# A change to a kernel

A Trainium2 kernel in raw Bass. Each change is traced through the code before it is run; then its result is given, and at the end why.

## The inputs

From the reference program:

~~~python
kernel_name = 'mk_cond_resid_d2_seqx_r4_e851e7'
~~~

The reference program's inputs, by name, type and shape:

~~~text
x: float32 [32, 256, 256]
cond_1024: float32 [32, 256]
L0_cond_router_W: float32 [512, 8]
L0_cond_router_bias: float32 [8]
L0_cond_w1: float32 [256, 512]
L0_cond_w3: float32 [256, 512]
L0_cond_w2: float32 [512, 256]
L0_cond_W1e: float32 [8, 256, 256]
L0_cond_W2e: float32 [8, 256, 256]
L1_cond_W: float32 [256, 512]
L1_cond_b: float32 [256]
L1_cond_alpha: float32 [256]
~~~

## The kernel

This version passes the check below. Parts that the changes do not touch are left out, as marked.

~~~python
from contextlib import ExitStack
import concourse.bass as bass
from concourse import mybir
F32 = mybir.dt.float32
F16 = mybir.dt.float16
ALU = mybir.AluOpType
ACT = mybir.ActivationFunctionType
AX_X = mybir.AxisListType.X
P = 128
TOPK = 2
N_SHARED = 1
# ... lines 12 to 25 stand in the diff
PAD = -3.0e38
N_CONST = 27
def moe_gated_recurrence(nc, x, cond, router_w, router_b, w1, w3, w2, w1e, w2e, gate_w, gate_b, alpha, out):
    NB, T, C = x.shape
    E, _, HE = w1e.shape
    HS = w1.shape[1]
    SMALL = 7
    KC = C // P
    TT = P // NB
    NJ = 4
    TG = NJ * TT
    G = NJ * P
    NG = T // TG
    HALF = TG // 2
    STEP = KC * NB
    MID = HS // P
    assert KC == 2 and HE == 2 * P and MID == 4 and E == 8 and NG == 16
    assert sum(k == EXPERT for k, _ in UNITS) == E * HE // P
    WUP = 64.0
    UP = 0.5 * WUP
    WDN = 64.0
    MEAN = 0.5 / ((N_SHARED + TOPK) * WDN)
    x_in = x.rearrange("b (g j t) c -> g t b j c", j=NJ, t=TT)
    out_v = out.rearrange("b (g h j t) c -> g h t b j c", h=2, j=NJ // 2, t=TT)
    with ExitStack() as ctx:
        def sb(name, shape, dt=F32):
            return ctx.enter_context(nc.sbuf_tensor(name, shape, dt))
# ... lines 53 to 62 stand in the diff
        w2e_s = [sb(f"w2e_{h}", [P, E, KC, C], F16) for h in ("high", "low")]
        w13_s = [sb(f"w13_{h}", [P, 2, KC, HS], F16) for h in ("high", "low")]
        w2_s = [sb(f"w2_{h}", [P, MID, C], F16) for h in ("high", "low")]
        gw = sb("gw", [P, KC, 2 * C])
        gwt = [sb(f"gwt_{h}", [P, 2 * KC, C], F16) for h in ("high", "low")]
        rw = sb("rw", [P, 2 * KC, E])
        rwx = sb("rwx", [P, KC, E])
        gb_in = sb("gb_in", [2, C])
        gb_full = sb("gb_full", [2, C])
        gb_hi = sb("gb_hi", [2, C], F16)
        gb_lo = sb("gb_lo", [2, C], F16)
        gb_lo2 = sb("gb_lo2", [2, C], F16)
        gb = sb("gb", [2, C], F16)
        ones2 = sb("ones2", [2, HALF * NB], F16)
# ... lines 77 to 80 left out
        ident = sb("ident", [P, P])
        ident16 = sb("ident16", [P, P], F16)
        pick2 = sb("pick2", [16, E])
        pick = sb("pick", [16, E, P], F16)
        cond_in = sb("cond_in", [NB, C])
        cond_t = sb("cond_t", [P, KC, TT, NB])
        cond_lg = sb("cond_lg", [P, NJ, E])
        rbias = sb("rbias", [P, NJ, E])
        x_tok = sb("x_tok", [P, 2, NJ, C])
        xq = sb("xq", [P, 2, KC, G])
        xs = [sb(f"xs_{h}", [P, 2, KC, G], F16) for h in ("high", "low")]
        lg = sb("lg", [P, NJ, E])
        sg = sb("sg", [P, NJ, E])
        sel = sb("sel", [P, NJ, 16])
        top8 = sb("top8", [P, NJ, 8])
        seek = sb("seek", [P, NJ, 8])
        left = sb("left", [P, NJ, 16])
        fence = sb("fence", [P, 1])
        mask = sb("mask", [P, NJ, E])
        smask = sb("smask", [P, NJ, E])
        den = sb("den", [P, NJ])
        deps = sb("deps", [P, NJ])
        drec = sb("drec", [P, NJ])
# ... lines 104 to 110 left out
        combt = sb("combt", [16, G], F16)
        spread = sb("spread", [P, 2, E, G])
        NH, NR = 2, 4
        act32 = sb("act32", [P, NH, G])
        half32 = sb("half32", [P, G])
        prod32 = sb("prod32", [P, NH, G])
# ... lines 117 to 119 left out
        hist = sb("hist", [P, TG, KC, NB])
        hs = [sb(f"hs_{h}", [P, 2, KC, NB], F16) for h in ("high", "low")]
# ... lines 122 to 131 left out
        s_gw = sem("s_gw")
        s_stage = [sem(f"s_stage{i}") for i in range(NSTAGE)]
        s_ident = sem("s_ident")
# ... lines 135 to 137 left out
        s_turn0 = sem("s_turn0")
        s_gwhi = sem("s_gwhi")
        s_gwlo = sem("s_gwlo")
# ... lines 141 to 146 left out
        s_prod = sem("s_prod")
# ... lines 148 to 157 left out
        s_h = sem("s_h")
        s_hhi = sem("s_hhi")
        s_hlo = sem("s_hlo")
        s_hl = sem("s_hl")
        s_turnx = sem("s_turnx")
        s_xq = sem("s_xq")
        s_xhi = sem("s_xhi")
# ... lines 165 to 172 left out
        s_combt = sem("s_combt")
# ... lines 174 to 177 left out
        s_otok = sem("s_otok")
        s_out = [sem("s_out_first"), sem("s_out_second")]
        class Body:
            def __init__(self, g, n, loads=None):
# ... lines 182 to 184 left out
                self.tail = 1 <= n <= NG
                self.prep = n + 1 < NG
                self.late = 2 <= n <= NG + 1
            def there(self, what, part, n):
                if what == OUT:
# ... lines 190 to 207 stand in the diff
            elif what == OUT:
                eng.wait_ge(s_otok, g * 2 + part + 1)
            elif what == LOGITS:
                eng.wait_ge(s_lg, g + 1)
            elif what == TURN_G:
                eng.wait_ge(s_combt, g + 1)
            else:
                eng.wait_ge(s_spr, g * E + part + 1)
        ring_at, at = [], 0
# ... lines 217 to 229 stand in the diff
            if kind == "w1e":
                src, dst = w1e[i].rearrange("(k p) h -> p k h", p=P), [w[:, i] for w in w1e_s]
            elif kind == "w2e":
                src, dst = w2e[i].rearrange("(k p) h -> p k h", p=P), [w[:, i] for w in w2e_s]
            elif kind == "w13":
                src, dst = (w1, w3)[i].rearrange("(k p) h -> p k h", p=P), [w[:, i] for w in w13_s]
            else:
                src, dst = w2.rearrange("(k p) h -> p k h", p=P), [w[:, :, :] for w in w2_s]
            k, w = src.shape[1], src.shape[2]
            return src, [d.rearrange("p k h -> p (k h)") for d in dst], k, w
# ... lines 240 to 248 stand in the diff
            for n in range(NG - 1, NG + 2):
                body(Body(n, n))
        def bcast(ap):
            return ap[:].rearrange("p (j a) -> p j a", a=1).broadcast_to([P, NJ, E])
        def flat(ap):
            return ap.rearrange("p t k b -> p (t k b)")
        def flat3(ap):
            return ap.rearrange("p k b -> p (k b)")
# ... lines 257 to 266 stand in the diff
            def load_x(g, par):
                for t in range(TT):
                    sp.dma_start(x_tok[NB * t:NB * (t + 1), par, :, :], x_in[g, t]).then_inc(s_x[par], 16)
            def load_weight(n):
                src, _, k, w = conv_parts(CONV[n])
                if n >= NSTAGE:
                    sp.wait_ge(s_conv, n - NSTAGE + 1)
                sp.dma_start(stage[:, n % NSTAGE, 0:k * w].rearrange("p (k w) -> p k w", k=k),
                             src).then_inc(s_stage[n % NSTAGE], 16)
            def body(b):
                if b.prep:
                    if b.n >= 1:
                        sp.wait_ge(s_turnx, b.g * KC)
                    load_x(b.g + 1, (b.n + 1) % 2)
                for part, there, g in ((1, b.late, b.g - 2), (0, b.tail, b.g - 1)):
                    if there:
                        sp.wait_ge(s_otok, g * 2 + part + 1)
                        for t in range(TT):
                            sp.dma_start(out_v[g, part, t], o_tok[NB * t:NB * (t + 1), part, :, :]
                                         ).then_inc(s_out[part], 16)
# ... lines 287 to 304 stand in the diff
            for k in range(KC):
# ... lines 306 to 315 stand in the diff
                for s in range(TG):
                    pool.wait_ge(s_h, (b.g - 1) * TG + s + 1)
                    nc.gpsimd.tensor_tensor(hl[:, s % 2], hist[:, (s - 1) % TG], leak[:], ALU.mult
                                            ).then_inc(s_hl, 1)
            pool.wait_ge(s_const, N_CONST)
            run_bodies(pool, body)
        @block.scalar
        def _(act):
            nc.scalar.preload_act_table(ACT.Gelu)
            def act_turn_x(b, kc):
                g, par = b.g + 1, (b.n + 1) % 2
                act.wait_ge(s_turnx, g * KC + kc + 1)
# ... lines 328 to 336 stand in the diff
                    act.wait_ge(s_comb, b.g + 1)
                nc.scalar.activation(sg[:], lg[:], ACT.Sigmoid).then_inc(s_sg, 1)
                nc.scalar.preload_act_table(ACT.Gelu)
            def act_turn_g(b):
# ... lines 341 to 352 stand in the diff
                act.wait_ge(s_turno, g * 2 + part + 1)
# ... lines 354 to 360 stand in the diff
                if kind == EXPERT:
                    n = n_exp[u] - 1
                    if n >= NH:
# ... lines 364 to 376 stand in the diff
                act.wait_ge(s_prod, g * NU + u + 1)
                if b.n - back > 0 or u >= NR:
                    act.wait_ge(s_down, g * NU + u - NR + 1)
                nc.scalar.activation(hid[0][:, u % NR], prod32[:, u % NH], ACT.Copy).then_inc(s_hi, 1)
            def act_z(b):
                act.wait_ge(s_z, b.g * KC)
                nc.scalar.activation(flat(zs[0][:]), flat(zq[:, (b.n - 1) % 2]), ACT.Copy
                                     ).then_inc(s_zhi, 1)
            def act_gate(b, s):
                r = b.g - 1
                act.wait_ge(s_step, r * TG + s + 1)
                nc.scalar.activation(th[:, s % 2].rearrange("p k b -> p (k b)"), gate_sums(s), ACT.Tanh,
                                     scale=0.5 / UP).then_inc(s_th, 1)
            def act_h(b, s):
                r = b.g - 1
                act.wait_ge(s_pre, r * TG + s + 1)
                if b.n > 1 and s in (0, HALF):
                    act.wait_ge(s_och, r * 2 if s else r * 2 - 1)
                src = flat3(pre[:, s % 2])
                nc.scalar.activation(flat3(hist[:, s]), src, ACT.Tanh).then_inc(s_h, 1)
                nc.scalar.activation(flat3(hs[0][:, s % 2]), src, ACT.Tanh).then_inc(s_hhi, 1)
            def spare_use(b, u):
                use = {TURN_X: act_turn_x, TURN_G: lambda b, _: act_turn_g(b), SPREAD: act_spread, OUT: act_out,
                       LOGITS: lambda b, _: None}
                for what, part, slot in SPARE:
                    if slot == u and b.there(what, part, b.n):
                        use[what](b, part)
            def body(b):
# ... lines 405 to 410 stand in the diff
                        act_high(b, 0, u - 1)
                    elif u == 0 and b.tail:
                        act_high(b, 1, NU - 1)
                    if rec:
# ... lines 415 to 417 left out
                    if u == 2 and b.tail:
                        act_z(b)
                    if u == SIGMOID_SLOT and b.prep:
                        act_sigmoid(b)
                    spare_use(b, u)
            def conv(n):
                _, dst, k, w = conv_parts(CONV[n])
                act.wait_ge(s_stage[n % NSTAGE], 16 * (n // NSTAGE + 1))
                nc.scalar.activation(dst[0], stage[:, n % NSTAGE, 0:k * w], ACT.Copy, scale=WUP
                                     ).then_inc(s_convhi, 1)
            act.wait_ge(s_condt, 1)
# ... lines 429 to 449 stand in the diff
            def link(ins):
                done[0] += 1
                ins.then_inc(s_const, 1)
                dve.wait_ge(s_const, done[0])
            def low_x(b, kc):
                g, par = b.g + 1, (b.n + 1) % 2
                dve.wait_ge(s_xhi, g * KC + kc + 1)
                dve.tensor_tensor(xs[1][:, par, kc, :], xq[:, par, kc, :], xs[0][:, par, kc, :],
                                  ALU.subtract).then_inc(s_xlo, 1)
            def logits(b):
                g = b.g + 1
# ... lines 461 to 467 stand in the diff
                g = b.g + 1
                def step(n, *ins):
                    if first <= n <= last:
                        if n > 0:
# ... lines 472 to 482 left out
                step(0, lambda: dve.tensor_tensor(sel[:, :, 0:E], sg[:], rbias[:], ALU.add))
                step(1, lambda: dve.memset(fence[:], 0.0), *[(lambda j=j: dve.max(top8[:, j], sel[:, j, 0:E])) for j in range(NJ)])
                step(2, lambda: dve.tensor_copy(seek[:, :, 0:TOPK], top8[:, :, 0:TOPK]))
                step(3, lambda: dve.memset(fence[:], 0.0), *[(lambda j=j: dve.match_replace(left[:, j], seek[:, j], sel[:, j], TAKEN))
                          for j in range(NJ)])
                step(4, lambda: dve.tensor_tensor(mask[:], left[:, :, 0:E], sel[:, :, 0:E], ALU.not_equal))
                step(5, lambda: dve.tensor_tensor(smask[:], mask[:], sg[:], ALU.mult))
# ... lines 490 to 492 left out
                step(8, lambda: dve.reciprocal(drec[:], deps[:]),
                     lambda: dve.tensor_scalar(alt[:], okay[:], -1.0 / TOPK, 1.0 / TOPK, ALU.mult, ALU.add))
                step(9, lambda: dve.tensor_tensor(part_b[:], mask[:], bcast(alt), ALU.mult),
                     lambda: dve.tensor_tensor(okrec[:], drec[:], okay[:], ALU.mult))
                step(10, lambda: gates_end(g))
            def gates_end(g):
                dve.tensor_tensor(part_a[:], smask[:], bcast(okrec), ALU.mult).then_inc(s_gates, 1)
# ... lines 500 to 504 left out
                return dve.tensor_tensor(comb16[:, :, 1, :], comb[:], comb16[:, :, 0, :], ALU.subtract)
            def product(b, u):
                kind, m = UNITS[u]
                if b.n > 0 or u >= NH:
                    dve.wait_ge(s_lo, b.g * NU + u - NH + 1)
                    dve.wait_ge(s_hi, b.g * NU + u - NH + 1)
                if kind == EXPERT:
                    n = n_exp[u] - 1
                    dve.wait_ge(s_gelu, b.g * NE + n + 1)
                    if m == 0:
                        dve.wait_ge(s_spr, b.g * E + E)
                    dve.tensor_tensor(prod32[:, u % NH], act32[:, n % NH], spread[:, b.n % 2, m // 2, :],
                                      ALU.mult).then_inc(s_prod, 1)
                else:
# ... lines 519 to 529 stand in the diff
                if b.n - back > 0 or u >= NR:
                    dve.wait_ge(s_down, g * NU + u - NR + 1)
                dve.tensor_tensor(hid[1][:, u % NR], prod32[:, u % NH], hid[0][:, u % NR], ALU.subtract
                                  ).then_inc(s_lo, 1)
            def residual(b):
                par = (b.n - 1) % 2
# ... lines 536 to 538 left out
                for kc in range(KC):
                    dve.scalar_tensor_tensor(zq[:, par, :, kc, :],
                                             y_ps[kc][:].rearrange("p (t b) -> p t b", b=NB), MEAN,
                                             xq[:, par, kc, :].rearrange("p (t b) -> p t b", b=NB),
                                             ALU.mult, ALU.add).then_inc(s_z, 1)
            def low_z(b):
                dve.wait_ge(s_zhi, b.g)
                dve.tensor_tensor(flat(zs[1][:]), flat(zq[:, (b.n - 1) % 2]), flat(zs[0][:]), ALU.subtract
                                  ).then_inc(s_zlo, 1)
            def rec_pre(b, s):
                r = b.g - 1
                z = zq[:, (b.n - 1) % 2, s]
                dve.wait_ge(s_th, r * TG + s + 1)
                dve.scalar_tensor_tensor(flat3(gz[:]), flat3(th[:, s % 2]), 1.0, flat3(z), ALU.add, ALU.mult
                                         ).then_inc(s_gz, 1)
                dve.wait_ge(s_gz, r * TG + s + 1)
                dve.wait_ge(s_hl, r * TG + s + 1)
                dve.tensor_tensor(flat3(pre[:, s % 2]), flat3(gz[:]), flat3(hl[:, s % 2]), ALU.add
                                  ).then_inc(s_pre, 1)
            def rec_low(b, s):
                r = b.g - 1
                dve.wait_ge(s_hhi, r * TG + s + 2)
                dve.tensor_tensor(flat3(hs[1][:, s % 2]), flat3(hist[:, s]), flat3(hs[0][:, s % 2]),
                                  ALU.subtract).then_inc(s_hlo, 1)
            def out_channels(b, part):
                g = b.g - 1 - part
                par = (b.n - 1 - part) % 2
                if part == 1 or b.n > 1:
                    dve.wait_ge(s_turno, g * 2 + part)
                if part == 1:
                    dve.wait_ge(s_h, (g + 1) * TG + 1)
                else:
                    dve.wait_ge(s_h, g * TG + HALF + 1)
                for kc in range(KC):
                    ins = dve.scalar_tensor_tensor(o_ch[:, kc], zq[:, par, part * HALF:(part + 1) * HALF, kc, :],
                                                   2.0, hist[:, part * HALF:(part + 1) * HALF, kc, :],
                                                   ALU.mult, ALU.add)
                ins.then_inc(s_och, 1)
            def body(b):
# ... lines 578 to 585 stand in the diff
                        low(b, 0, u - 1)
                    elif u == 0 and b.tail:
                        low(b, 1, NU - 1)
                    if rec:
                        rec_low(b, s)
                    if u == 2 and b.tail:
                        residual(b)
                    if u == 3 and b.tail:
# ... lines 594 to 599 stand in the diff
                                low_x(b, part)
                        if u == SIGMOID_SLOT:
                            logits(b)
                        if u == ROUTE_SLOT:
# ... lines 604 to 606 left out
                    if u == REC_SLOT + HALF and b.tail:
                        out_channels(b, 0)
            def conv(n):
                _, dst, k, w = conv_parts(CONV[n])
                dve.wait_ge(s_convhi, n + 1)
                dve.scalar_tensor_tensor(dst[1], stage[:, n % NSTAGE, 0:k * w], WUP, dst[0],
                                         ALU.mult, ALU.subtract).then_inc(s_conv, 1)
# ... lines 614 to 617 left out
            dve.wait_ge(s_ident, 2)
            link(dve.tensor_copy(ident16[:], ident[:]))
            link(dve.tensor_tensor(pick2[:], ident[0:16, 0:E], ident[0:16, E:2 * E], ALU.add))
            for e in range(E):
                link(dve.tensor_scalar(pick[:, e, :], ones[0:16, :], pick2[:, e:e + 1], None, ALU.mult))
            dve.wait_ge(s_clg_ps, 1)
            for t in range(TT):
                ins = dve.tensor_copy(cond_t[:, :, t, :], bank[0][:, 0:STEP].rearrange("p (k b) -> p k b", k=KC))
# ... lines 626 to 628 left out
            link(dve.tensor_scalar(rwx[:], rw[:, 0:KC, :], 2.0, None, ALU.mult))
            dve.wait_ge(s_clg_ps, 2)
            link(dve.tensor_copy(cond_lg[:, 0, :], bank[1][:, 0:E]))
            for j in range(1, NJ):
                link(dve.tensor_copy(cond_lg[:, j, :], cond_lg[:, 0, :]))
            link(dve.tensor_scalar(al1[:], al[:], -1.0, 1.0, ALU.mult, ALU.add))
            for kc in range(KC):
                link(dve.tensor_scalar(leak[:, kc, :], ones[:, 0:NB], al1[:, kc:kc + 1], None, ALU.mult))
            link(dve.tensor_scalar(gb_full[:], gb_in[:], UP, None, ALU.mult))
            link(dve.tensor_copy(gb_hi[:], gb_full[:]))
            link(dve.tensor_tensor(gb_lo[:], gb_full[:], gb_hi[:], ALU.subtract))
            link(dve.tensor_scalar(gb_lo2[:], gb_lo[:], ident[0:2, 1:2], None, ALU.mult))
            link(dve.scalar_tensor_tensor(gb[:], gb_hi[:], ident[0:2, 0:1], gb_lo2[:], ALU.mult, ALU.add))
            assert done[0] == N_CONST
            prologue = Body(-1, -1)
# ... lines 644 to 663 stand in the diff
                last, n = None, len(chunks) * 3
                for i, k in enumerate(chunks):
                    for j, (a, c) in enumerate(((0, 0), (1, 0), (0, 1))):
                        last = pe.matmul(out_ap, w(a, k), mov(c, k), start=start and i == 0 and j == 0,
                                         stop=stop and i * 3 + j == n - 1, skip_group_check=True)
                return last
            def up(b, u):
                kind, m = UNITS[u]
# ... lines 672 to 678 stand in the diff
                    if b.n - back < 0:
                        return
                    v = max(i for i in range(NU) if ring_at[i] <= before)
                    if UNITS[v][0] == EXPERT:
                        pe.wait_ge(s_gelu, (b.g - back) * NE + n_exp[v])
                    elif before == ring_at[v] + 1:
                        pe.wait_ge(s_prod, (b.g - back) * NU + v + 1)
                    else:
                        pe.wait_ge(s_su, (b.g - back) * NS + n_sha[v])
                mov = lambda c, k: xs[c][:, par, k, :]
                if u == 0:
                    pe.wait_ge(s_xlo, b.g * KC + KC)
                if kind == EXPERT:
# ... lines 692 to 704 stand in the diff
                kind, m = UNITS[u]
                g = b.g - back
                e, h = m // 2, m % 2
                conv_ready(pe, b.n - back, ("w2e", e) if kind == EXPERT else ("w2", 0))
                if u == 0 and b.n - back > 0:
                    pe.wait_ge(s_z, g * KC)
                pe.wait_ge(s_lo, g * NU + u + 1)
                for kc in range(KC):
                    cols = slice(kc * P, (kc + 1) * P)
                    last = pairs(y_ps[kc][:],
                                 lambda a, k: (w2e_s[a][:, e, h, cols] if kind == EXPERT else w2_s[a][:, m, cols]),
                                 lambda c, k: hid[c][:, u % NR], u == 0, u == NU - 1, [0])
                last.then_inc(s_down, 1)
            def gate_fill(b):
                pe.wait_ge(s_zlo, b.g)
                for hf in range(2):
                    if b.n > 1:
                        pe.wait_ge(s_th, (b.g - 1) * TG if hf else (b.g - 1) * TG - HALF)
                    for jc in range(KC):
                        cols = slice(jc * P, (jc + 1) * P)
                        dst = gate_ps[hf][:].rearrange("p (t k b) -> p t k b", k=KC, b=NB)[:, :, jc, :]
                        pe.matmul(dst, gb[:, cols], ones2[:].rearrange("p (t b) -> p t b", b=NB),
                                  start=jc == 0, stop=False, skip_group_check=True)
                        pairs(dst, lambda a, k: gwt[a][:, KC + k, cols],
                              lambda c, k: zs[c][:, hf * HALF:(hf + 1) * HALF, k, :], False, False, range(KC))
            def gate_step(b, s):
                r = b.g - 1
                for c, weights, ready in ((0, (0, 1), s_hhi), (1, (0,), s_hlo)):
                    pe.wait_ge(ready, r * TG + s + 1)
                    for jc in range(KC):
                        for a in weights:
                            for k in range(KC):
                                last = pe.matmul(gate_sums(s)[:, jc * NB:(jc + 1) * NB], gwt[a][:, k, jc * P:(jc + 1) * P],
                                                 hs[c][:, (s - 1) % 2, k, :], start=False, stop=False,
                                                 skip_group_check=True)
                last.then_inc(s_step, 1)
            def spare_use(b, pos):
# ... lines 742 to 748 stand in the diff
                    if part == 0:
                        pe.wait_ge(s_x[par], b.loads * (16 * TT))
                    for j in range(NJ):
                        last = pe.transpose(ps[:, j * P:(j + 1) * P], x_tok[:, par, j, part * P:(part + 1) * P],
                                            ident[:])
                    last.then_inc(s_turnx, 1)
                elif what == LOGITS:
                    g, par = b.g + 1, (b.n + 1) % 2
                    pe.wait_ge(s_xq, g * KC + KC)
                    for j in range(NJ):
                        for k in range(KC):
                            last = pe.matmul(ps[:, j * E:(j + 1) * E], xq[:, par, k, j * P:(j + 1) * P],
                                             rwx[:, k, :], start=k == 0, stop=k == KC - 1)
# ... lines 762 to 768 stand in the diff
                    last.then_inc(s_turng, 1)
                elif what == SPREAD:
                    pe.wait_ge(s_combt, b.g + 2)
                    pe.matmul(ps[:], pick[:, part, :], combt[:], start=True, stop=True).then_inc(s_sprps, 1)
                else:
                    g = b.g - 1 - part
                    pe.wait_ge(s_och, g * 2 + part + 1)
                    for j in range(NJ // 2):
                        for kc in range(KC):
                            last = pe.transpose(ps[:, j * C + kc * P:j * C + (kc + 1) * P],
                                                o_ch[:, kc, j * TT:(j + 1) * TT, :].rearrange("p t b -> p (t b)"),
                                                ident[:])
                    last.then_inc(s_turno, 1)
            def body(b):
# ... lines 783 to 790 stand in the diff
                    if u < DOWN_LAG:
                        if b.tail:
# ... lines 793 to 798 stand in the diff
            pe.wait_ge(s_ident, 2)
            pe.wait_ge(s_cond, 16)
            for k in range(KC):
                last = pe.transpose(bank[0][:, k * NB:(k + 1) * NB], cond_in[:, k * P:(k + 1) * P],
                                    ident[0:NB, 0:NB])
            last.then_inc(s_clg_ps, 1)
            prologue = Body(-1, -1)
            PROLOGUE = [p for p, u in enumerate(SPARE) if u[0] != OUT]
# ... lines 807 to 810 left out
            for k in range(KC):
                last = pe.matmul(bank[1][:, 0:E], cond_t[:, k].rearrange("p t b -> p (t b)"), rw[:, KC + k, :],
                                 start=k == 0, stop=k == KC - 1)
            last.then_inc(s_clg_ps, 1)
# ... lines 815 to 831 stand in the diff
def kernel(**inputs):
    import numpy as _np
    import concourse.bacc as _bacc
    from concourse import mybir as _mybir
# ... lines 836 to 838 left out
    for name in _INS:
        a = _np.ascontiguousarray(inputs[name])
        arrays[f"in_{name}_dram"] = a
        args.append(nc.dram_tensor(f"in_{name}_dram", a.shape, _mybir.dt.from_np(a.dtype), kind="ExternalInput").ap())
    for i, (shape, dtype) in enumerate(_OUTS):
        dt = _mybir.dt.from_np(_np.dtype(dtype))
        args.append(nc.dram_tensor(f"out_{i}_dram", shape, dt, kind="ExternalOutput").ap())
# ... lines 846 to 849 left out
~~~

## The check

Each version is built for the chip and then run in the instruction-level simulator with its race detector on. The run must end, and the outputs must be finite and agree with the reference within bounds. A version can fail by a data race, a semaphore race, a deadlock, NaN or inf, wrong values, a read of memory that it has not written, or a refusal by the build. The simulator fills memory that was never written with NaN and refuses most reads of bytes that still belong to an earlier tile. The race detector takes semaphore waits and drains, with what follows from them, as order. Queue order serves between TensorE's matmuls and transposes, except in the row-tile case below; on another engine it does not order a compute instruction's write after an earlier compute instruction's read, whatever the distance. It also counts as data races, when nothing orders them, two engines on one PSUM bank and 32-partition quadrant, reads included; two matmuls from different row tiles of one tiling mode into one bank and quadrant; and two Pool instructions in which different Q7 cores both read or both write the same 16 partitions, the cores being counted from each operand's start partition. A wait on an engine's compute instruction covers its earlier compute instructions. Most reads of SBUF or PSUM bytes last written under another tensor's name are refused, padding included.

## Change 1, to the kernel above

~~~diff
--- before.py
+++ after.py
@@ -12,14 +12,14 @@
 EXPERT, SHARED = "expert", "shared"
 UNITS = []
 for _n in range(4):
-    UNITS += [(EXPERT, 4 * _n + _m) for _m in range(4)] + [(SHARED, _n)]
+    UNITS += [(EXPERT, 4 * _n), (EXPERT, 4 * _n + 1), (SHARED, _n), (EXPERT, 4 * _n + 2), (EXPERT, 4 * _n + 3)]
 NU = len(UNITS)
 DOWN_LAG = 2
 REC_SLOT = 4
 TURN_X, OUT, LOGITS, TURN_G, SPREAD = "turn_x", "out", "logits", "turn_g", "spread"
-SPARE = [(OUT, 1, 1), (TURN_X, 0, 3), (TURN_X, 1, 4), (LOGITS, 0, 6), (TURN_G, 0, 11),
-         (SPREAD, 0, 12), (SPREAD, 1, 13), (OUT, 0, 14), (SPREAD, 2, 14), (SPREAD, 3, 15),
-         (SPREAD, 4, 16), (SPREAD, 5, 17), (SPREAD, 6, 18), (SPREAD, 7, 19)]
+SPARE = [(OUT, 1, 2), (TURN_X, 0, 3), (TURN_X, 1, 4), (LOGITS, 0, 6), (TURN_G, 0, 11),
+         (SPREAD, 0, 12), (SPREAD, 1, 13), (OUT, 0, 14), (SPREAD, 2, 15), (SPREAD, 3, 16),
+         (SPREAD, 4, 17), (SPREAD, 5, 18), (SPREAD, 6, 19), (SPREAD, 7, 19)]
 SIGMOID_SLOT = 7
 ROUTE_SLOT = 8
 TAKEN = 3.0e38
@@ -53,10 +53,11 @@
         def sem(name):
             return ctx.enter_context(nc.semaphore(name))
         bank = [ctx.enter_context(nc.psum_tensor(f"bank{i}", [P, 512], F32)) for i in range(8)]
-        up_ps = bank[0:2]
-        y_ps = bank[2:4]
-        gate_ps = bank[4:6]
-        spare = bank[6:8]
+        RING = 3
+        up_ps = bank[0:RING]
+        y_ps = bank[3:5]
+        gate_ps = bank[5:7]
+        spare = bank[7]
         NSTAGE = 4
         stage = sb("stage", [P, NSTAGE, 1024])
         w1e_s = [sb(f"w1e_{h}", [P, E, KC, HE], F16) for h in ("high", "low")]
@@ -190,18 +191,15 @@
                     return (1 <= n <= NG) if part == 0 else (2 <= n <= NG + 1)
                 return 0 <= n + 1 < NG
         def released(eng, body, pos):
-            p, back = pos - 2, 0
-            while True:
+            p, back = pos - 1, 0
+            while p < 0 or not body.there(*SPARE[p][0:2], body.n - back):
+                p -= 1
                 if p < 0:
                     p += len(SPARE)
                     back += 1
-                n = body.n - back
-                if n < -1:
+                if body.n - back < -1:
                     return
-                what, part, _ = SPARE[p]
-                if body.there(what, part, n):
-                    break
-                p -= 2
+            what, part, _ = SPARE[p]
             g = (body.g - back - 1 - part) if what == OUT else (body.g - back + 1)
             if what == TURN_X:
                 eng.wait_ge(s_xhi, g * KC + part + 1)
@@ -217,13 +215,17 @@
         for kind, _ in UNITS:
             ring_at.append(at)
             at += 1 if kind == EXPERT else 2
-        assert at % 2 == 0
+        assert at % RING == 0
         n_exp = [sum(k == EXPERT for k, _ in UNITS[:u + 1]) for u in range(NU)]
         n_sha = [sum(k == SHARED for k, _ in UNITS[:u + 1]) for u in range(NU)]
         NE, NS = n_exp[-1], n_sha[-1]
-        CONV = [("w1e", 0), ("w2e", 0), ("w1e", 1), ("w2e", 1), ("w13", 0), ("w13", 1), ("w2", 0)]
-        for e in range(2, E):
-            CONV += [("w1e", e), ("w2e", e)]
+        CONV, CONV_SLOT = [], []
+        for u, (kind, m) in enumerate(UNITS):
+            keys = [("w1e", m // 2), ("w2e", m // 2)] if kind == EXPERT else [("w13", 0), ("w13", 1), ("w2", 0)]
+            for key in keys:
+                if key not in CONV:
+                    CONV.append(key)
+                    CONV_SLOT.append(max(u - 3, -1))
         CONV_AT = {key: n for n, key in enumerate(CONV)}
         def conv_parts(key):
             kind, i = key
@@ -240,9 +242,11 @@
         def conv_ready(eng, n, key):
             if n == 0:
                 eng.wait_ge(s_conv, CONV_AT[key] + 1)
-        def run_bodies(eng, body):
+        def run_bodies(eng, body, after_first=lambda: None):
             for n in range(3):
                 body(Body(n, n))
+                if n == 0:
+                    after_first()
             with eng.Fori(1, NG // 2 - 1) as i:
                 body(Body(i * 2 + 1, 3, i + 2))
                 body(Body(i * 2 + 2, 4, i + 2))
@@ -257,10 +261,7 @@
         def gate_sums(s):
             at_col = (s % HALF) * STEP
             return gate_ps[s // HALF][:, at_col:at_col + STEP]
-        def gate_view(pos):
-            return spare[pos % 2][0:16, 0:G // 2].bitcast(F16)
-        def spare_at(what, part=0):
-            return [p for p, u in enumerate(SPARE) if u[:2] == (what, part)][0]
+        gate_view = spare[0:16, 0:G // 2].bitcast(F16)
         block = ctx.enter_context(nc.Block())
         @block.sync
         def _(sp):
@@ -287,18 +288,18 @@
             sp.dma_start(cond_in[:], cond).then_inc(s_cond, 16)
             load_x(0, 0)
             sp.dma_start(rw[:], router_w.rearrange("(k p) e -> p k e", p=P)).then_inc(s_rw, 16)
-            for n in range(NSTAGE):
-                load_weight(n)
-            for n in range(NSTAGE, 7):
+            for n in range(len(CONV)):
                 load_weight(n)
             sp.dma_start(gw[:], gate_w.rearrange("(k p) c -> p k c", p=P)).then_inc(s_gw, 16)
-            for n in range(7, len(CONV)):
-                load_weight(n)
             run_bodies(sp, body)
             for part in range(2):
                 sp.wait_ge(s_out[part], 16 * TT * NG)
         @block.gpsimd
         def _(pool):
+            nc.gpsimd.memset(ident[:], 0.0).then_inc(s_ident, 1)
+            pool.wait_ge(s_ident, 1)
+            nc.gpsimd.affine_select(out=ident[:], in_=ident[:], compare_op=ALU.not_equal, fill=1.0,
+                                    base=0, pattern=[[-1, P]], channel_multiplier=1).then_inc(s_ident, 1)
             for i in range(NJ):
                 pool.dma_start(rbias[:, i, :], router_b.rearrange("(a e) -> a e", a=1).broadcast_to([P, E])
                                ).then_inc(s_small, 16)
@@ -306,10 +307,6 @@
                 pool.dma_start(al[:, k:k + 1], alpha.rearrange("(k p a) -> k p a", p=P, a=1)[k]).then_inc(s_small, 16)
             pool.dma_start(gb_in[:], gate_b.rearrange("(a c) -> a c", a=1).broadcast_to([2, C])
                            ).then_inc(s_small, 16)
-            nc.gpsimd.memset(ident[:], 0.0).then_inc(s_ident, 1)
-            pool.wait_ge(s_ident, 1)
-            nc.gpsimd.affine_select(out=ident[:], in_=ident[:], compare_op=ALU.not_equal, fill=1.0,
-                                    base=0, pattern=[[-1, P]], channel_multiplier=1).then_inc(s_ident, 1)
             def body(b):
                 if not b.tail:
                     return
@@ -328,9 +325,8 @@
                 if b.n >= 1:
                     act.wait_ge(s_z, (g - 1) * KC)
                     act.wait_ge(s_up, (g - 1) * NU)
-                ps = spare[spare_at(TURN_X, kc) % 2]
-                nc.scalar.activation(xq[:, par, kc, :], ps[:], ACT.Copy, scale=0.5).then_inc(s_xq, 1)
-                nc.scalar.activation(xs[0][:, par, kc, :], ps[:], ACT.Copy, scale=0.5).then_inc(s_xhi, 1)
+                nc.scalar.activation(xq[:, par, kc, :], spare[:], ACT.Copy, scale=0.5).then_inc(s_xq, 1)
+                nc.scalar.activation(xs[0][:, par, kc, :], spare[:], ACT.Copy, scale=0.5).then_inc(s_xhi, 1)
             def act_sigmoid(b):
                 act.wait_ge(s_lg, b.g + 2)
                 if b.n >= 0:
@@ -341,12 +337,12 @@
                 act.wait_ge(s_turng, b.g + 2)
                 if b.n >= 0:
                     act.wait_ge(s_sprps, (b.g + 1) * E)
-                nc.scalar.activation(combt[:], gate_view(spare_at(TURN_G)), ACT.Copy).then_inc(s_combt, 1)
+                nc.scalar.activation(combt[:], gate_view, ACT.Copy).then_inc(s_combt, 1)
             def act_spread(b, e):
                 act.wait_ge(s_sprps, (b.g + 1) * E + e + 1)
                 if b.n >= 1:
                     act.wait_ge(s_prod, b.g * NU)
-                nc.scalar.activation(spread[:, (b.n + 1) % 2, e, :], spare[spare_at(SPREAD, e) % 2][:],
+                nc.scalar.activation(spread[:, (b.n + 1) % 2, e, :], spare[:],
                                      ACT.Copy).then_inc(s_spr, 1)
             def act_out(b, part):
                 g = b.g - 1 - part
@@ -354,7 +350,7 @@
                 if b.n - 1 - part >= 1:
                     act.wait_ge(s_out[part], 16 * TT * g)
                 nc.scalar.activation(o_tok[:, part].rearrange("p j c -> p (j c)"),
-                                     spare[spare_at(OUT, part) % 2][:], ACT.Copy).then_inc(s_otok, 1)
+                                     spare[:], ACT.Copy).then_inc(s_otok, 1)
             def act_unit(b, u):
                 kind, m = UNITS[u]
                 act.wait_ge(s_up, b.g * NU + u + 1)
@@ -364,13 +360,13 @@
                         act.wait_ge(s_prod, b.g * NU + n_exp.index(n - NH + 1) + 1)
                     elif b.n > 0:
                         act.wait_ge(s_prod, (b.g - 1) * NU + n_exp.index(NE + n - NH + 1) + 1)
-                    nc.scalar.activation(act32[:, n % NH], up_ps[ring_at[u] % 2][:], ACT.Gelu,
+                    nc.scalar.activation(act32[:, n % NH], up_ps[ring_at[u] % RING][:], ACT.Gelu,
                                          scale=1.0 / UP).then_inc(s_gelu, 1)
                 else:
                     n = n_sha[u] - 1
                     if b.n > 0 or n >= 1:
                         act.wait_ge(s_su, b.g * NS + n)
-                    nc.scalar.activation(half32[:], up_ps[ring_at[u] % 2][:], ACT.Tanh,
+                    nc.scalar.activation(half32[:], up_ps[ring_at[u] % RING][:], ACT.Tanh,
                                          scale=0.5 / UP).then_inc(s_tanh, 1)
             def act_high(b, back, u):
                 g = b.g - back
@@ -405,6 +401,9 @@
                 for u in range(NU):
                     s = u - REC_SLOT
                     rec = b.tail and 0 <= s < TG
+                    for n in range(len(CONV)):
+                        if b.n == 0 and CONV_SLOT[n] == u:
+                            conv(n)
                     if rec:
                         act_gate(b, s)
                     if u > 0 and b.units:
@@ -429,21 +428,21 @@
             prologue = Body(-1, -1)
             act_turn_x(prologue, 0)
             act_turn_x(prologue, 1)
-            for n in range(4):
-                conv(n)
             act_sigmoid(prologue)
+            for n in range(len(CONV)):
+                if CONV_SLOT[n] < 0:
+                    conv(n)
             act_turn_g(prologue)
             for e in range(E):
                 act_spread(prologue, e)
-            for n in range(4, len(CONV)):
-                conv(n)
-            for i in range(2):
-                act.wait_ge(s_turn0, i + 1)
-                nc.scalar.activation(flat3(gwt[0][:, KC * i:KC * i + KC]), gate_ps[i][:], ACT.Copy,
-                                     scale=(UP, WUP)[i]).then_inc(s_gwhi, 1)
-            nc.scalar.activation(hist[:, TG - 1], cond_t[:, :, 0, :], ACT.Copy).then_inc(s_h, 1)
-            nc.scalar.activation(hs[0][:, 1], cond_t[:, :, 0, :], ACT.Copy).then_inc(s_hhi, 1)
-            run_bodies(act, body)
+            def recurrence_setup():
+                for i in range(2):
+                    act.wait_ge(s_turn0, i + 1)
+                    nc.scalar.activation(flat3(gwt[0][:, KC * i:KC * i + KC]), gate_ps[i][:], ACT.Copy,
+                                         scale=(UP, WUP)[i]).then_inc(s_gwhi, 1)
+                nc.scalar.activation(hist[:, TG - 1], cond_t[:, :, 0, :], ACT.Copy).then_inc(s_h, 1)
+                nc.scalar.activation(hs[0][:, 1], cond_t[:, :, 0, :], ACT.Copy).then_inc(s_hhi, 1)
+            run_bodies(act, body, recurrence_setup)
         @block.vector
         def _(dve):
             done = [0]
@@ -461,7 +460,7 @@
                 dve.wait_ge(s_lgps, g + 1)
                 if b.n >= 0:
                     dve.wait_ge(s_sg, g)
-                dve.tensor_tensor(lg[:], spare[spare_at(LOGITS) % 2][:, 0:NJ * E].rearrange(
+                dve.tensor_tensor(lg[:], spare[:, 0:NJ * E].rearrange(
                     "p (j e) -> p j e", j=NJ), cond_lg[:], ALU.add).then_inc(s_lg, 1)
             R_STEPS = 10
             def route(b, first, last):
@@ -519,11 +518,11 @@
                     n = n_sha[u] - 1
                     r = ring_at[u]
                     dve.wait_ge(s_tanh, b.g * NS + n + 1)
-                    dve.scalar_tensor_tensor(prod32[:, u % NH], half32[:], 1.0, up_ps[r % 2][:],
+                    dve.scalar_tensor_tensor(prod32[:, u % NH], half32[:], 1.0, up_ps[r % RING][:],
                                              ALU.add, ALU.mult).then_inc(s_su, 1)
                     dve.wait_ge(s_su, b.g * NS + n + 1)
                     dve.scalar_tensor_tensor(prod32[:, u % NH], prod32[:, u % NH], 0.5 / (UP * UP),
-                                             up_ps[(r + 1) % 2][:], ALU.mult, ALU.mult).then_inc(s_prod, 1)
+                                             up_ps[(r + 1) % RING][:], ALU.mult, ALU.mult).then_inc(s_prod, 1)
             def low(b, back, u):
                 g = b.g - back
                 dve.wait_ge(s_hi, g * NU + u + 1)
@@ -578,8 +577,9 @@
                 for u in range(NU):
                     s = u - REC_SLOT
                     rec = b.tail and 0 <= s < TG
-                    if u == 0 and b.late:
-                        out_channels(b, 1)
+                    for n in range(len(CONV)):
+                        if b.n == 0 and CONV_SLOT[n] == u:
+                            conv(n)
                     if rec:
                         rec_pre(b, s)
                     if u > 0 and b.units:
@@ -594,6 +594,8 @@
                         low_z(b)
                     if b.units:
                         product(b, u)
+                    if u == 1 and b.late:
+                        out_channels(b, 1)
                     if b.prep:
                         for what, part, slot in SPARE:
                             if what == TURN_X and slot == u:
@@ -644,20 +646,20 @@
             low_x(prologue, 0)
             low_x(prologue, 1)
             logits(prologue)
-            for n in range(4):
-                conv(n)
+            for n in range(len(CONV)):
+                if CONV_SLOT[n] < 0:
+                    conv(n)
             route(prologue, 0, R_STEPS)
-            for n in range(4, len(CONV)):
-                conv(n)
-            for i in range(2):
-                dve.wait_ge(s_gwhi, i + 1)
-                dve.scalar_tensor_tensor(flat3(gwt[1][:, KC * i:KC * i + KC]), gate_ps[i][:], (UP, WUP)[i],
-                                         flat3(gwt[0][:, KC * i:KC * i + KC]), ALU.mult, ALU.subtract
-                                         ).then_inc(s_gwlo, 1)
-            dve.wait_ge(s_hhi, 1)
-            dve.tensor_tensor(flat3(hs[1][:, 1]), flat3(hist[:, TG - 1]), flat3(hs[0][:, 1]),
-                              ALU.subtract).then_inc(s_hlo, 1)
-            run_bodies(dve, body)
+            def recurrence_setup():
+                for i in range(2):
+                    dve.wait_ge(s_gwhi, i + 1)
+                    dve.scalar_tensor_tensor(flat3(gwt[1][:, KC * i:KC * i + KC]), gate_ps[i][:], (UP, WUP)[i],
+                                             flat3(gwt[0][:, KC * i:KC * i + KC]), ALU.mult, ALU.subtract
+                                             ).then_inc(s_gwlo, 1)
+                dve.wait_ge(s_hhi, 1)
+                dve.tensor_tensor(flat3(hs[1][:, 1]), flat3(hist[:, TG - 1]), flat3(hs[0][:, 1]),
+                                  ALU.subtract).then_inc(s_hlo, 1)
+            run_bodies(dve, body, recurrence_setup)
         @block.tensor
         def _(pe):
             def pairs(out_ap, w, mov, start, stop, chunks):
@@ -672,7 +674,7 @@
                 par = b.n % 2
                 r = ring_at[u]
                 def free(slot):
-                    before = slot - 2
+                    before = slot - RING
                     back = 0
                     if before < 0:
                         before, back = before + at, 1
@@ -692,13 +694,13 @@
                     e, h = m // 2, m % 2
                     conv_ready(pe, b.n, ("w1e", e))
                     free(r)
-                    pairs(up_ps[r % 2][:], lambda a, k: w1e_s[a][:, e, k, h * P:(h + 1) * P], mov,
+                    pairs(up_ps[r % RING][:], lambda a, k: w1e_s[a][:, e, k, h * P:(h + 1) * P], mov,
                           True, True, range(KC)).then_inc(s_up, 1)
                 else:
                     for i in range(2):
                         conv_ready(pe, b.n, ("w13", i))
                         free(r + i)
-                        last = pairs(up_ps[(r + i) % 2][:], lambda a, k: w13_s[a][:, i, k, m * P:(m + 1) * P],
+                        last = pairs(up_ps[(r + i) % RING][:], lambda a, k: w13_s[a][:, i, k, m * P:(m + 1) * P],
                                      mov, True, True, range(KC))
                     last.then_inc(s_up, 1)
             def down(b, back, u):
@@ -742,7 +744,7 @@
                 what, part, _ = SPARE[pos]
                 if not b.there(what, part, b.n):
                     return
-                ps = spare[pos % 2]
+                ps = spare
                 released(pe, b, pos)
                 if what == TURN_X:
                     g, par = b.g + 1, (b.n + 1) % 2
@@ -762,7 +764,7 @@
                     last.then_inc(s_lgps, 1)
                 elif what == TURN_G:
                     pe.wait_ge(s_comb, b.g + 2)
-                    view = gate_view(pos)
+                    view = gate_view
                     for j in range(NJ):
                         last = pe.transpose(view[:, j * P:(j + 1) * P],
                                             comb16[:, j].rearrange("p a e -> p (a e)"), ident16[:])
@@ -783,8 +785,6 @@
                 for u in range(NU):
                     if b.units:
                         up(b, u)
-                    if u == 3 and b.tail:
-                        gate_fill(b)
                     s = u - REC_SLOT
                     if b.tail and 0 <= s < TG:
                         gate_step(b, s)
@@ -793,6 +793,8 @@
                             down(b, 1, NU - DOWN_LAG + u)
                     elif b.units:
                         down(b, 0, u - DOWN_LAG)
+                    if u == 3 and b.tail:
+                        gate_fill(b)
                     for pos, (what, part, slot) in enumerate(SPARE):
                         if slot == u:
                             spare_use(b, pos)
@@ -815,17 +817,17 @@
             pe.wait_ge(s_const, N_CONST)
             for p in PROLOGUE[2:]:
                 spare_use(prologue, p)
-            pe.wait_ge(s_gw, 16)
-            for i in range(2):
-                for k in range(KC):
-                    for jc in range(KC):
-                        c0 = (i * KC + k) * P
-                        last = pe.transpose(gate_ps[i][:, k * C + jc * P:k * C + (jc + 1) * P],
-                                            gw[:, jc, c0:c0 + P], ident[:])
-                last.then_inc(s_turn0, 1)
-            pe.wait_ge(s_h, 1)
-            pe.wait_ge(s_gwlo, 2)
-            run_bodies(pe, body)
+            def recurrence_setup():
+                pe.wait_ge(s_gw, 16)
+                for i in range(2):
+                    for k in range(KC):
+                        for jc in range(KC):
+                            c0 = (i * KC + k) * P
+                            last = pe.transpose(gate_ps[i][:, k * C + jc * P:k * C + (jc + 1) * P],
+                                                gw[:, jc, c0:c0 + P], ident[:])
+                    last.then_inc(s_turn0, 1)
+                pe.wait_ge(s_gwlo, 2)
+            run_bodies(pe, body, recurrence_setup)
 _INS = ['x', 'cond_1024', 'L0_cond_router_W', 'L0_cond_router_bias', 'L0_cond_w1', 'L0_cond_w3', 'L0_cond_w2',
         'L0_cond_W1e', 'L0_cond_W2e', 'L1_cond_W', 'L1_cond_b', 'L1_cond_alpha']
 _OUTS = [((32, 256, 256), 'float32')]
~~~

### Trace

1. The hunks, in order.
- UNITS moves each shared unit to third of five. SPARE becomes one serial list, with OUT 1 at slot 2 and SPREAD 6 and 7 both at slot 19.
- PSUM: `up_ps` is banks 0-2, `y_ps` 3-4, `gate_ps` 5-6, `spare` bank 7.
- `released` looks back one position instead of two.
- `at % RING`. CONV follows unit order, and `CONV_SLOT` gives the slot of each conversion.
- `run_bodies` gains `after_first`. `gate_view` becomes a single view.
- SP issues every `load_weight`, then `gw`, then its bodies.
- Pool builds `ident` before its small DMAs.
- ACT and DVE read `spare`, index `up_ps` modulo 3, and run late conversions inside body 0. Their recurrence set-up moves after body 0.
- DVE `out_channels(b, 1)` moves to u == 1, after `product`.
- PE: `free` uses RING, `gate_fill` follows `down`, the gate transposes move after body 0, and `pe.wait_ge(s_h, 1)` goes.

2. Ring arithmetic. 16 expert units take one slot each and 4 shared units take two, so at = 24, and 24 % 3 = 0. Unit starts are 0, 1, 2 (and 3), 4, 5, 6, 7, 8 (and 9), and so on. `free(4)` gives before = 1, the bank of unit 1, and waits on that unit's `s_gelu`. `free(5)` gives before = 2, v = 2, which is shared with before != ring_at + 1, so it waits on `s_su`. `free(6)` gives before = 3 = ring_at[2] + 1, so it waits on `s_prod`. Each wait names the last reader of the bank being reused; for the first shared slot, ACT's tanh read precedes `s_su` through `s_tanh`. The ring is consistent.

3. Does `released` miss a position at the wrap? For pos 0, p starts at -1. The loop subtracts first, so p = -2, then p = 12 and back = 1. That is SPREAD 6, not SPREAD 7 at position 13. OUT 1 in body n therefore waits only for `s_spr` at n*8 + 7. Could its transposes meet ACT's read of SPREAD 7 in bank 7? OUT 1 also waits on `s_och`, which is raised by `out_channels(b, 1)` at u == 1. On DVE that follows `product(b, 0)`, whose m == 0 branch has `dve.wait_ge(s_spr, b.g * E + E)`. The eighth spread is thus covered for n = 2 to 15. In n = 16 the preceding body has no spread and the search descends to OUT 0, which is right; n = 17 is alike. The skipped position is covered by that DVE wait.

4. The other wraps. TURN_X 0 in body 0 has pos - 1 = 0 (OUT 1, absent), then -1, which wraps to 13 with back = 1: SPREAD 7 of the prologue, g = 0, wait 8. This is correct. In the prologue back = 1 gives n = -2, and it returns with no earlier spare use to protect.

5. The new conversion schedule. By unit: w1e0 and w2e0 are conversions 0, 1 (u = 0); w13 0, w13 1 and w2 are 2, 3, 4 (u = 2); e1 is 5, 6 (u = 3); e2 is 7, 8 (u = 5); e3 is 9, 10 (u = 8); e4 is 11, 12 (u = 10); e5 is 13, 14 (u = 13); e6 is 15, 16 (u = 15); e7 is 17, 18 (u = 18). `max(u - 3, -1)` gives slots -1 for 0 to 4, then 0, 2, 5, 7, 10, 12, 15. Only conversions 0 to 4 run in the prologue, so `s_conv` reaches 5 there. Slot 0 of body 0 brings it to 7, slot 2 to 9, and slot 5 would bring it to 11.

6. SP against that schedule. `for n in range(len(CONV)): load_weight(n)` covers all 19, and `if n >= NSTAGE: sp.wait_ge(s_conv, n - NSTAGE + 1)` with NSTAGE = 4 means load 13 needs `s_conv` >= 10 and load 18 needs 15. SP's queue continues to `gw` and `run_bodies(sp, body)` only after load 18. Conversion 14, the fifteenth, sits in slot 10 of body 0. What else does SP owe body 0?

7. `load_x(b.g + 1, (b.n + 1) % 2)` in SP's body 0 is the load of group 1 into `x_tok[:, 1]`, raising `s_x[1]`. The only earlier call is `load_x(0, 0)`, which raises `s_x[0]`. Group 1 is therefore not requested until SP has passed every weight load.

8. Who needs group 1? PE in body 0, slot 3, calls `spare_use` for TURN_X part 0, present since 0 <= 1 < 16. It runs `pe.wait_ge(s_x[par], b.loads * (16 * TT))` with par = 1. The default of `loads` is in an unprinted line; the loop passes i + 2 for n = 2i + 1, whose next group 2i + 2 is load i + 2 of its parity. By that rule body 0 asks for one load, 16 * TT with TT = 128 / 32 = 4, so 64.

9. The engines at that moment. PE stands at slot 3 on `s_x[1]` >= 64, which is 0. ACT in slot 3 reaches `act_turn_x(b, 0)` with `act.wait_ge(s_turnx, g * KC + kc + 1)`, that is 3; the prologue gave 2, and the third comes from PE's stalled transposes. ACT cannot get to slot 5, where conversion 9 begins. DVE in slot 3 reaches `low_x(b, 0)`, waiting for `s_xhi` 3, which ACT has not raised; its `conv(9)` is also at slot 5, behind `s_convhi`. `s_conv` stays at 9. SP has issued loads up to 12 (which needs 9) and stands at load 13, waiting for 10.

10. Is there an escape? The cycle is SP load 13 -> DVE conv 9 -> DVE and ACT slot 3 -> PE slot 3 -> SP `load_x(1, 1)`. Pool issues no `x` load, and each of these engines takes its own stream in order, so SP cannot pass its wait. The Trainium skill says semaphore waits for a DMA happen on the issuing sequencer before dispatch, so `load_x` is not dispatched past the stalled weight load. Before the change every conversion ran ahead of the bodies, so the loads could drain; here that no longer holds.

11. Remaining places. In the prologue `act_sigmoid` before the conversions needs `logits`, which DVE issues before its own; no cycle there. `gw` is consumed only after body 0, but it too sits behind load 18. The removed `s_h` wait is followed by `gate_step` waits on `s_hhi` and `s_hlo`. The doubled slot 19 has PE waiting for SPREAD 6 and ACT supplying it in the same slot.

12. Weighing: the bank reuse closes through `product(b, 0)`'s wait on `s_spr`. The circular wait of steps 6 to 10 is fixed by counts and occurs on every schedule in body 0, before any output is stored. The forecast is that the run stalls at slot 3 of the first body.

Verdict before the run: it deadlocks (chance of passing: 3 in 100).

### Result

The version deadlocked.

~~~text
DeadlockException: Deadlock detected!
simulate(): machine quiescent with 30 timeline(s) still parked — deadlock:
  core 0 I-2542: parked on SemWait { wait: SyncWait { sync_type: semaphore, id: 140, ant_name: Some("s_xhi"), wait_mode: sem_ge_imm, wait_value: Some(3), wait_reg: None }, receive_overhead_ns: 7 }
  core 0 I-326: parked on SemWait { wait: SyncWait { sync_type: semaphore, id: 134, ant_name: Some("s_h"), wait_mode: sem_ge_imm, wait_value: Some(1), wait_reg: None }, receive_overhead_ns: 35 }
[cut]
~~~

## Trying a fix

Steps 6 to 10 found this fault: `s_xhi` 3 is `low_x` of step 9, and `s_h` 1 is Pool waiting in body 1; the rest is cut. A repair must issue `load_x(1, 1)` before load 13's wait; `after_first` does so and keeps the late conversions.

~~~diff
--- before.py
+++ after.py
@@ -289,8 +289,9 @@
             load_x(0, 0)
             sp.dma_start(rw[:], router_w.rearrange("(k p) e -> p k e", p=P)).then_inc(s_rw, 16)
-            for n in range(len(CONV)):
-                load_weight(n)
-            sp.dma_start(gw[:], gate_w.rearrange("(k p) c -> p k c", p=P)).then_inc(s_gw, 16)
-            run_bodies(sp, body)
+            def load_weights():
+                for n in range(len(CONV)):
+                    load_weight(n)
+                sp.dma_start(gw[:], gate_w.rearrange("(k p) c -> p k c", p=P)).then_inc(s_gw, 16)
+            run_bodies(sp, body, load_weights)
             for part in range(2):
                 sp.wait_ge(s_out[part], 16 * TT * NG)
~~~

SP's body 0 only issues `load_x(1, 1)`, without a wait, into a half of `x_tok` not used before. Slot 3 can then finish, conversion 9 runs, and load 18 needs only conversion 14 of slot 10. `gw` still precedes its use after body 0, and `load_x(2, 0)` still precedes body 1's slot 3. The main risk is a hidden race in the serial spare bank or the three-bank ring; their waits appear to close. Chance of passing: 88 in 100.

The patched version passed the check.

The pass confirms the cause and the patch cures it: group 1's load now precedes every weight load, and the late conversions stay. The order within SP's queue is somewhat earlier than needed, since only load 13 and what stands behind it had to follow it; no part of the change is given up. The try's "must" was too strict: conversions 9 to 14 placed ahead of the waits of slot 3, or group 1's load issued from another engine's queue, would break the cycle too. Of the printed waits on `s_h`, only Pool's first one in body 1 asks for 1. The ring, `released` and the moved set-ups were not tested alone, and the patched version was not run on a chip.

## Why change 1 failed

The deciding rule comes from the code's counts and from the Trainium skill's DMA page: a wait is held on the issuing sequencer, so a load queued behind it is not dispatched. Before the change every conversion preceded the bodies, so all weight loads could drain before SP's body 0. A chip would hang too.

The trace in hindsight. Steps 6 to 10 decided it and hold. The message adds a park on `s_h`, likely Pool's, which the trace did not name. Step 8 infers the default of `loads`, which stands in unprinted lines; any value of at least 1 gives the same stall, since `s_x[1]` has had no increment. The bank reuse closed in step 3 was not reached in the failing run; the same `released` stands in the patched version, which passed, and there the wait in `product(b, 0)` still covers the skipped position. It is not the only cover: in slot 2, before OUT 1, `free(3)` makes PE wait for the GELU of unit 0 of the same body, which follows SPREAD 7 on ACT.

To carry over. When work that releases staging slots moves later, list what the DMA queue still has to issue behind its waits for those slots, and check whether anything that now comes ahead of that work needs any of it.
